# A change to a kernel

A Trainium2 kernel in raw Bass. Each change is traced through the code before it is run; then its result is given, and at the end why.

## The inputs

From the reference program:

~~~python
kernel_name = 'mk_perceiver_d2_seqx_r2_e4c3b0'
~~~

The reference program's inputs, by name, type and shape:

~~~text
x: float32 [1, 512, 512]
ctx_1024: float32 [1, 8192, 512]
mask_BxS2_bk0: bool [1, 8192]
mask_Bx1xSxS2_ik1: int32 [1, 1, 512, 8192]
L0_xattn_Wq: float32 [512, 512]
L0_xattn_bq: float32 [512]
L0_xattn_Wkv: float32 [1024, 512]
L0_xattn_bkv: float32 [1024]
L0_xattn_qn_w: float32 [32]
L0_xattn_qn_b: float32 [32]
L0_xattn_kn_w: float32 [32]
L0_xattn_kn_b: float32 [32]
L0_xattn_Wo: float32 [512, 512]
L0_xattn_bo: float32 [512]
L0_attn_w_qkv: float32 [512, 1536]
L0_attn_b_qkv: float32 [1536]
L0_attn_w_out: float32 [512, 512]
L0_attn_b_out: float32 [512]
L0_ffn_router: float32 [512, 8]
L0_ffn_W1: float32 [8, 512, 2048]
L0_ffn_W2: float32 [8, 2048, 512]
L1_xattn_Wq: float32 [512, 512]
L1_xattn_bq: float32 [512]
L1_xattn_Wk: float32 [512, 512]
L1_xattn_bk: float32 [512]
L1_xattn_Wv: float32 [512, 512]
L1_xattn_bv: float32 [512]
L1_xattn_Wo: float32 [512, 512]
L1_xattn_bo: float32 [512]
L1_attn_cantor_coords: float32 [1024]
L1_attn_Wq: float32 [512, 512]
L1_attn_Wk: float32 [512, 512]
L1_attn_Wv: float32 [512, 512]
L1_attn_Wo: float32 [512, 512]
L1_attn_bo: float32 [512]
L1_ffn_Wg: float32 [512, 8]
L1_ffn_W1: float32 [8, 512, 1024]
L1_ffn_W2: float32 [8, 1024, 512]
~~~

## The kernel

This version passes the check below. Parts that the changes do not touch are left out, as marked.

~~~python
from contextlib import ExitStack
import numpy as np
import concourse.bass as bass
from concourse import mybir
F32 = mybir.dt.float32
BF16 = mybir.dt.bfloat16
I32 = mybir.dt.int32
U8 = mybir.dt.uint8
ALU = mybir.AluOpType
ACT = mybir.ActivationFunctionType
AX = mybir.AxisListType
P = 128
D = 512
T = 512
NQ = T // P
DC = D // P
# ... lines 17 to 72 left out
class Attention:
    def __init__(self, name, wq, wk, wv, wo, bo, fixed=None, count=None, norm=False, row_mask=False,
# ... lines 75 to 78 left out
        self.norm = norm
        self.row_mask = row_mask
# ... lines 81 to 84 left out
        if fixed is not None:
# ... lines 86 to 89 left out
        self.order = list(range(KT_))[::-1] if fixed == 0 else list(range(KT_))
        self.bq, self.bk, self.bv = [f"{name}_b{x}" if name != "L1a" else "zero" for x in "qkv"]
class Chip:
    pass
def blocks_to_do(eng, m, L):
    if L.fixed is not None:
        return 1
    return eng.value_load(m.CTL[0:1, L.count:L.count + 1], min_val=0, max_val=NB)
UNWAITED = []
def wait_alone(eng, sem, value):
    eng.wait_ge(sem, value)
    eng.sem_inc(UNWAITED[0], 1)
def to_raise(m, loops, further={}):
# ... lines 103 to 105 left out
    m.raises += [(sem, 1 + further.get(sem, 0)) for sem in fresh]
    return 1
def raise_all(nc, m):
# ... lines 109 to 111 left out
    for sem, amount in raises:
        nc.gpsimd.sem_inc(sem, amount)
def one(j):
    return slice(j, j + 1) if isinstance(j, int) else bass.ds(j, 1)
def first_iterations(nc, i):
    return nc.s_assert_within(i, 0, NB // 4 - 1, skip_runtime_bounds_check_because="inside If(i < NB // 4)")
def active_loop(eng, n, body, also=None):
    with eng.Fori(0, NB // 4) as group:
        with eng.If(group * 4 < n):
            with eng.Fori(0, 4) as j:
# ... lines 122 to 124 left out
                if also is not None:
                    also(i)
def over_blocks(eng, L, n, body):
    if L.fixed is not None:
# ... lines 129 to 131 left out
def active_blocks(nc, m, tag, count):
# ... lines 133 to 136 left out
    class Parts:
# ... lines 138 to 149 left out
        def vector(dve):
# ... lines 151 to 164 left out
            v.tensor_scalar(LST, m.ramp[0:NB, 1:NB + 1], POS, F, ALU.is_equal, ALU.mult).then_inc(steps_done, 1)
# ... lines 166 to 169 left out
        def tensor(pe):
# ... lines 171 to 176 left out
            t.matmul(m.bank[3][0:1, 1:1 + NB], m.index[0:NB, 0:1], LST, start=True, stop=True).then_inc(products_done, 1)
    return Parts
def unmasked_blocks(nc, m, tag, unmasked, count):
    steps_done, products_done = m.sem(tag + "_dve"), m.sem(tag + "_pe")
    F, POS, LST, RF = m.small[0:NB, 80:81], m.small[0:NB, 82:83], m.small[0:NB, 84:84 + NB], m.small[:, 116:120]
    class Parts:
        listed, listed_at = steps_done, 12
        @staticmethod
        def vector(dve):
# ... lines 186 to 195 left out
            v.tensor_scalar(m.RN[:, :], m.RA[:, :], NEG, None, ALU.mult).then_inc(steps_done, 1)
            v.tensor_scalar(m.RNROW[:, :], m.RAROW[:, :], NEG, None, ALU.mult).then_inc(steps_done, 1)
# ... lines 198 to 202 left out
            v.tensor_scalar(LST, m.ramp[0:NB, 1:NB + 1], POS, F, ALU.is_equal, ALU.mult).then_inc(steps_done, 1)
# ... lines 204 to 207 left out
        def tensor(pe):
# ... lines 209 to 223 left out
            t.matmul(m.bank[3][0:1, 1:1 + NB], m.index[0:NB, 0:1], LST, start=True, stop=True).then_inc(products_done, 1)
    return Parts
def normalised_rows(nc, m, tag):
    steps_done, std_ready, transposed, copied = m.sem(tag + "_ln"), m.sem(tag + "_ln_sqrt"), m.sem(tag + "_ln_tr"), m.sem(tag + "_ln_xnt")
    ST, MV, SD = m.small[:, 0:24], m.small[:, 24:32], m.small[:, 32:36]
    class Parts:
        ready = copied
        @staticmethod
        def vector(dve):
# ... lines 233 to 243 left out
            for t in range(NQ):
                v.tensor_scalar(m.XN[:, t, :], m.X[:, t, :], MV[:, 2 * t:2 * t + 1], SD[:, t:t + 1],
                                ALU.subtract, ALU.mult).then_inc(steps_done, 1)
# ... lines 247 to 269 left out
def normalised_tiles(nc, m, n, turned):
# ... lines 271 to 273 left out
    class Parts:
        ready = copied
        @staticmethod
        def vector(dve, q):
# ... lines 278 to 286 left out
            v.tensor_scalar(m.XN[:, q, :], m.X[:, q, :], MV[:, 2 * q:2 * q + 1], SD[:, q:q + 1],
                            ALU.subtract, ALU.mult).then_inc(steps_done, 1)
# ... lines 289 to 306 left out
def centre(dve, v, W, MW, centred, x):
    Wg = W[:, :, x * P:(x + 1) * P].rearrange("p c (h f) -> p c h f", f=HD)
    mean = MW[:, DC * G * x:DC * G * (x + 1)].rearrange("p (c h) -> p c h", h=G)
    v.tensor_reduce(mean, Wg, AX.X, ALU.add).then_inc(centred, 1)
    dve.wait_ge(centred, 3 * x + 1)
    v.tensor_scalar(mean, mean, 1.0 / HD, None, ALU.mult).then_inc(centred, 1)
    dve.wait_ge(centred, 3 * x + 2)
    v.tensor_tensor(Wg, Wg, mean.unsqueeze(3).to_broadcast([P, DC, G, HD]), ALU.subtract).then_inc(centred, 1)
def rows(g, n=HD):
    return slice(HD * g, HD * g + n)
def row_maxima(nc, m, L):
    n = L.name + "_max"
    dyn, norm = L.fixed is None, L.norm
    N = normalised_rows(nc, m, n) if dyn and not L.keys_begun else None
    U = unmasked_blocks(nc, m, n + "_blocks", m.UNMASKED[:, :, :], L.lists) if L.lists is not None else None
    S = active_blocks(nc, m, n + "_active", L.count) if L.first else None
    keys_centred = m.sem(n + "_wk_centred", norm)
    whole = dyn and not L.row_mask
    counting = norm
    wq_loaded, wv_loaded = m.sem(n + "_wq", norm), m.sem(n + "_wv", not L.keys_begun)
    steps_done, centred = m.sem(n + "_dve"), m.sem(n + "_centred", norm)
    q_projected, q_read = m.sem(n + "_qproj"), m.sem(n + "_qread")
    biases_read, query_ready = (m.sem(n + x, norm) for x in ("_bmean", "_qfull"))
    q_variance, q_root, q_inverse, q_spread, q_scaled = (m.sem(n + x, norm) for x in ("_qvar", "_qroot", "_qrstd", "_qspread", "_qscaled"))
    zeroed, slots_cleared, slots_zeroed = m.sem(n + "_zeroed", dyn), m.sem(n + "_slots", L.fixed == 0), m.sem(n + "_parts_zero")
    if not dyn:
        m.bias_loaded = m.sem(n + "_parts")
    m.fresh = []
    context_loaded, values_context = m.sem(n + "_ctx", dyn), m.sem(n + "_ctxv", dyn)
    mask_loaded, k_projected, k_read = m.sem(n + "_mask"), m.sem(n + "_kproj"), m.sem(n + "_kread")
    v_projected, v_read = m.sem(n + "_vproj"), m.sem(n + "_vread")
    scores_ready, scores_taken, bias_ready = m.sem(n + "_scores"), m.sem(n + "_taken"), m.sem(n + "_bias", dyn)
    squared, inverse_ready, keys_final = m.sem(n + "_sq", norm), m.sem(n + "_rstd", norm), m.sem(n + "_kfull", dyn)
    maxima_done, mask_summed = m.sem(n + "_block", whole), m.sem(n + "_summed", L.row_mask)
    first_context = [m.sem(f"{n}_ctx_first{d}", norm) for d in range(DC)]
    values_stored = [m.sem(f"{n}_vstored{kb}", dyn) for kb in range(KT_)]
    keys_stored = [m.sem(f"{n}_kstored{c}", dyn) for c in range(DC)]
    count_loaded, counted = [m.sem(f"{n}_count_mask{u}", counting) for u in range(4)], m.sem(n + "_counted", counting)
    NS = DC * NQ
    QF = m.QF
    KSRC, VSRC = (m.CT, m.CTV) if dyn else (m.XNT, m.XNT)
    NK = DC + 1 if norm else DC
    values_list = [("v", kb, d) for kb in range(KT_) for d in range(DC)]
    beside, beside_last = ([("k", c, d) for c in range(DC) for d in range(DC)] + values_list), values_list
    if not dyn:
        beside_last = [(x, c, d) for c in range(1, DC) for x in "kq" for d in range(DC)] + values_list
    def after_quad(k, todo, first=0):
        k, n = k - first, NS - first
        return todo[k * len(todo) // n:(k + 1) * len(todo) // n] if k >= 0 else []
    VAR_AFTER, INVERSE_AFTER, SPREAD_AFTER = 8, (9, 10), 11
    order = list(range(NS))
    if norm:
        order.insert(SPREAD_AFTER + 1, "spread")
    NPAIR = 2 * len(order)
    PRE = 2 if norm else 0
    begun = L.keys_begun
    further = {sem: 16 for sem in values_stored}
    if norm:
        further[context_loaded] = 16
    if begun:
        further.update({mask_loaded: 16, context_loaded: 16, k_projected: DC, k_read: DC, keys_final: DC})
    B = to_raise(m, dyn, further)
    def first_pair(i):
        return i * NPAIR + PRE + B
    def chunk_scored(i, c):
        return first_pair(i) + 2 * (order.index(c * NQ + NQ - 1) + 1)
    def spread_pair(i):
        return first_pair(i) + 2 * order.index("spread")
    def value_bank(kb):
        return m.bank[7 - kb % 2] if dyn else m.bank[6 + kb % 2]
    def block_of(eng, j):
        at = slice(L.count + 1 + j, L.count + 2 + j) if isinstance(j, int) else bass.ds(j + (L.count + 1), 1)
        return bass.ds(eng.value_load(m.CTL[0:1, at], min_val=0, max_val=NB - 1), 1)
    class Parts:
        @staticmethod
        def sync(sp):
            if S:
                sp.wait_ge(S.listed, S.listed_at)
            nb = blocks_to_do(sp, m, L)
            def load_context(j, t, sem):
                sp.dma_start(t[:, :, :], m.d["ctx"][block_of(sp, j)].rearrange("a p c k -> (a p) c k")).then_inc(sem, 16)
            def load_mask(j):
                b = block_of(sp, j)
                if L.row_mask:
                    sp.dma_start(m.MI[:, :, :], m.d["mask_q"][b].rearrange("a p t k -> (a p) t k")).then_inc(mask_loaded, 16)
                else:
                    sp.dma_start(m.KMW[:, :], m.d["keymask"][b].to_broadcast([P, KB // 4])).then_inc(mask_loaded, 16)
            def keep_keys(j, c):
                wait_alone(sp, keys_final, j * DC + c + 1 + B)
                sp.dma_start(m.KSAVE[one(j), :, c, :].rearrange("a p n -> (a p) n"), m.KF[:, c, :]).then_inc(keys_stored[c], 16)
# ... lines 397 to 399 left out
            if dyn and not begun:
# ... lines 401 to 405 left out
            if dyn and not begun:
                load_mask(0)
            for t, src, sem in ((m.WQ, L.wq, wq_loaded), (m.WV, L.wv, wv_loaded)):
                if not begun and (dyn or t is m.WV):
                    sp.dma_start(t[:, :, :], m.d[src].rearrange("(c p) n -> p c n", p=P)).then_inc(sem, 16)
            if not dyn:
                sp.dma_start(m.MB[:, :, :], m.d["biases"][L.fixed, 0]).then_inc(mask_loaded, 16)
# ... lines 413 to 416 left out
                    sp.dma_start(m.XS[:, :], m.d["zeros"].to_broadcast(list(m.XS.shape))).then_inc(slots_cleared, 16)
                    sp.wait_ge(slots_cleared, 16)
                return nb
            sp.wait_ge(k_projected, DC + B)
            with sp.If(nb > 1):
                load_context(1, m.CT, context_loaded)
            if begun:
                with sp.If(nb < 2):
                    load_context(0, m.CT, context_loaded)
            sp.wait_ge(q_projected, DC)
            load_context(0, m.CTV, values_context)
            for c in range(DC):
                keep_keys(0, c)
            def load_counted(i):
                with sp.If(i < NB // 4):
                    i4 = first_iterations(nc, i)
                    wait_alone(sp, counted, i * 4 * NQ + B)
                    for u in range(4):
                        sp.dma_start(m.COUNT[u], m.d["mask_q"][bass.ds(i4 * 4 + u, 1)].rearrange("a p t k -> (a p) t k")).then_inc(count_loaded[u], 16)
            def body(i):
# ... lines 437 to 443 stand in the diff
                        load_context(i + 2, m.CT, context_loaded)
                    keep_values(i, 0)
                    keep_values(i, 1)
                    for c in range(DC - 1):
                        keep_keys(i + 1, c)
                    keep_values(i, 2)
                    keep_values(i, 3)
                    with sp.If(i + 2 < nb):
                        load_context(i + 1, m.CTV, values_context)
                    keep_keys(i + 1, DC - 1)
            def count_rest(i):
                with sp.If(i >= nb):
                    load_counted(i)
            active_loop(sp, nb, body, count_rest if counting else None)
            for sem in values_stored + keys_stored:
                wait_alone(sp, sem, nb * 16 + B)
            return nb
        @staticmethod
        def tensor(pe):
            if S:
                S.tensor(pe)
            t = nc.tensor
            def project_keys(j, x, d):
                bank = m.bank[6 + x % 2] if dyn else m.bank[6]
                if x == 0 and norm and isinstance(j, int):
                    pe.wait_ge(first_context[d], 16 + B)
                if d == 0:
                    if x == 0 and dyn and not (norm and isinstance(j, int)):
                        pe.wait_ge(context_loaded, j * 16 + 16 + B)
                        if not isinstance(j, int):
                            pe.wait_ge(v_read, (j - 1) * KT_ + B)
                    if dyn:
                        pe.wait_ge(k_read, j * NK + max(0, x - 1) + B)
                    elif x:
                        pe.wait_ge(k_read, x)
                n0 = T // 2 if x == 0 and not dyn else 0
# ... lines 480 to 482 left out
            def project_queries(c, d):
# ... lines 484 to 488 left out
                n0 = T // 2 if c == 0 and not dyn else (NQ - 1) * P if c < 2 and begun else 0
# ... lines 490 to 492 left out
            def variances(j):
                pe.wait_ge(k_read, j * NK + DC - 1 + B)
# ... lines 495 to 498 left out
            def project_values(i, kb, d, keys_before, tokens):
                if d == 0:
                    if kb == 0:
                        if tokens is m.CTV and dyn:
                            pe.wait_ge(values_context, i * 16 + 16 + B)
                        if tokens is m.CT:
# ... lines 505 to 507 left out
                        pe.wait_ge(k_read, keys_before * NK - (NK - DC) + B)
                    elif kb == 1:
                        if dyn:
                            pe.wait_ge(k_read, keys_before * NK + B)
# ... lines 512 to 518 left out
            def spread(j, before, at):
                pe.wait_ge(inverse_ready, j * 4 + 4 + B)
                for half in range(2):
                    pe.wait_ge(scores_taken, before + max(0, 2 * at - 2 + half))
                    for e in range(2):
                        c = 2 * half + e
                        last = t.matmul(m.pair[(2 * at + half) % 3][:, e, :], m.head_rows[rows(c), :], m.RSTD[rows(c), :],
                                        start=True, stop=True)
                    last.then_inc(scores_ready, 1)
            def quad(i, at, k):
                c, q = k // NQ, k % NQ
                k0, k1 = L.keys_of[q]
                if q == 0:
                    pe.wait_ge(query_ready if norm else q_read, c + 1)
                    pe.wait_ge(keys_final if dyn else k_read, i * DC + c + 1 + B)
                for half in range(2):
                    pe.wait_ge(scores_taken, first_pair(i) + max(0, 2 * at - 2 + half))
                    for e in range(2):
                        g = 2 * half + e
                        last = t.matmul(m.pair[(2 * at + half) % 3][:, e, k0:k1], QF[rows(g), c, q * P:(q + 1) * P],
                                        m.KF[rows(g), c, k0:k1], start=True, stop=not whole)
                    if not whole:
                        last.then_inc(scores_ready, 1)
                if not whole:
                    return
                if k == 0:
                    pe.wait_ge(bias_ready, i + 1 + B)
                for half in range(2):
                    for e in range(2):
                        g = 2 * half + e
                        last = t.matmul(m.pair[(2 * at + half) % 3][:, e, :], m.PICK[rows(g, 4), :], m.KEYROW[rows(g, 4), :],
                                        start=False, stop=True)
                    last.then_inc(scores_ready, 1)
# ... lines 552 to 554 left out
            def scores(i, ahead):
                for at, k in enumerate(order if ahead else range(NS)):
                    if k == "spread":
                        spread(i + 1, first_pair(i), at)
# ... lines 559 to 608 left out
            if not begun:
# ... lines 610 to 618 left out
            if norm:
                pe.wait_ge(inverse_ready, 4 + B)
                for half in range(2):
                    for e in range(2):
                        c = 2 * half + e
                        last = t.matmul(m.pair[1 + half][:, e, :], m.head_rows[rows(c), :], m.RSTD[rows(c), :], start=True, stop=True)
                    last.then_inc(scores_ready, 1)
                pe.wait_ge(k_read, NK + B)
# ... lines 627 to 630 left out
            else:
                pe.wait_ge(centred, 3 * DC)
                project_queries(3, 0)
                pe.wait_ge(scores_taken, PRE + B)
# ... lines 635 to 639 left out
            if not begun:
# ... lines 641 to 645 left out
            def body(i):
                with pe.If(i + 1 < nb):
                    scores(i, True)
                with pe.If(i + 1 >= nb):
                    if begun:
# ... lines 651 to 656 left out
        def scalar(act, at_last):
# ... lines 658 to 666 left out
            def keys(j, c):
                if dyn:
                    act.wait_ge(keys_final, j * DC + B)
                act.wait_ge(k_projected, j * NK + c + 1 + B)
# ... lines 671 to 674 left out
                a.activation((m.KW if dyn else m.KF)[:, c, :], bank, ACT.Identity, bias=b).then_inc(k_read, 1)
            def key_roots(j):
                act.wait_ge(k_projected, j * NK + DC + 1 + B)
                a.activation(m.RSTD, m.bank[6], ACT.Sqrt, bias=m.EPS[:, :]).then_inc(k_read, 1)
            def finish_keys(j, c, free):
                act.wait_ge(scores_taken, (B if free is None else spread_pair(free)) + c // 2 + 1)
                act.wait_ge(keys_stored[c], j * 16 + B)
                if free is not None:
                    act.wait_ge(scores_ready, chunk_scored(free, c))
                a.activation(m.KF[:, c, :], m.KW[:, c, :], ACT.Identity, bias=m.vec("kn_b")[:, 0:1],
                             scale=m.vec("kn_w")[:, 0:1]).then_inc(keys_final, 1)
# ... lines 686 to 714 left out
            if not begun:
                act.wait_ge(steps_done, 6)
                keys(0, 0)
                N.root(act)
                for c in range(1, DC - 1):
                    keys(0, c)
                N.copies(act)
                keys(0, DC - 1)
                key_roots(0)
                squared_query(0)
                squared_query(1)
                query_roots(0)
                finish_keys(0, 0, None)
                finish_keys(0, 1, None)
                finish_keys(0, 2, None)
                squared_query(2)
                finish_keys(0, 3, None)
                finish_query(0)
                finish_query(1)
                squared_query(3)
                query_roots(2)
# ... lines 736 to 743 stand in the diff
                    masked(i)
                def count_one(u):
                    if counting:
                        with act.If(i < NB // 4):
                            count(first_iterations(nc, i), u)
                with act.If(i + 1 < nb):
                    keys(i + 1, 0)
                    keys(i + 1, 1)
                    count_one(0)
                    keys(i + 1, 2)
                    count_one(1)
                    keys(i + 1, 3)
                    if norm:
                        key_roots(i + 1)
                    count_one(2)
                    values(i, 0)
                    values(i, 1)
                    if norm:
                        for c in range(DC - 1):
                            finish_keys(i + 1, c, i)
# ... lines 764 to 775 left out
                with act.If(i >= nb):
                    with act.If(i < NB // 4):
                        for u in range(4):
                            count(first_iterations(nc, i), u)
            active_loop(act, nb, body, count_four if counting else None)
            return nb
        @staticmethod
        def gpsimd(pool):
            g = nc.gpsimd
            if S:
                pool.wait_ge(q_projected, DC)
            g.memset(m.NMX, 0.0).then_inc(slots_zeroed, 1)
            pool.wait_ge(slots_zeroed, 1)
            g.memset(m.NMX.rearrange("p (a w) -> p a w", w=HD)[:, :, 3:4], 1.0).then_inc(slots_zeroed, 1)
            if not dyn:
                return 1
            if begun:
                pool.wait_ge(scores_taken, 2 + PRE + B)
            for c in range(DC):
                g.memset(m.PSUMS[c], 0.0).then_inc(zeroed, 1)
            g.memset(m.OACC[:, :, :], 0.0).then_inc(zeroed, 1)
# ... lines 797 to 816 stand in the diff
        def vector(dve, at_last):
            if S:
                S.vector(dve)
            nb = blocks_to_do(dve, m, L)
            v = nc.vector
            def invert(j, part):
                dve.wait_ge(k_read, j * NK + DC + 1 + B)
                s = m.RSTD[:, P * part:P * part + P]
                v.reciprocal(s, s).then_inc(inverse_ready, 1)
            def scale(before, at):
                for half in range(2):
# ... lines 828 to 841 stand in the diff
                dve.wait_ge(mask_loaded, i * 16 + 16 + B)
                v.tensor_scalar(m.KEYROW, m.KM[:, 0:KB], m.mask_factor, m.mask_offset, ALU.mult, ALU.add).then_inc(bias_ready, 1)
            def scale_query(c):
                dve.wait_ge(q_spread, c + 1)
# ... lines 846 to 854 stand in the diff
                    dve.wait_ge(bias_ready, i + 1 + B)
                else:
                    dve.wait_ge(mask_loaded, 16)
                for at, k in enumerate(order if ahead else range(NS)):
                    if k == "spread":
                        scale(first_pair(i), at)
                        continue
                    c, q = k // NQ, k % NQ
                    k0, k1 = L.keys_of[q]
                    for half in range(2):
                        h = G * c + 2 * half
                        at_pair = first_pair(i) + 2 * at + half
                        pair = m.pair[(2 * at + half) % 3]
                        if whole:
# ... lines 869 to 874 stand in the diff
                        for e in range(2):
                            mx = m.MX[:, H * q + h + e:H * q + h + e + 1]
                            last = v.tensor_tensor_reduce(m.JUNK[:, 2 * half + e, k0:k1], pair[:, e, k0:k1], bias, 1.0, mx,
                                                          ALU.add, ALU.max, mx)
                        last.then_inc(scores_taken, 1)
                    if norm and k == 0:
                        with dve.If(i < 1):
                            scale_query(2)
                            scale_query(3)
                    if ahead and norm and k in INVERSE_AFTER:
                        for part in range(2):
                            invert(i + 1, 2 * INVERSE_AFTER.index(k) + part)
                if whole:
                    dve.wait_ge(scores_taken, first_pair(i) + 2 * (len(order) if ahead else NS))
                    v.tensor_tensor(m.MX[:, :], m.MX[:, :], m.MXW[:, :], ALU.max).then_inc(maxima_done, 1)
                    wait_alone(dve, maxima_done, i + 1 + B)
            v.memset(m.MX[:, :], LOWEST).then_inc(steps_done, 1)
            if norm:
                v.memset(m.EPS[:, :], 1e-6).then_inc(steps_done, 1)
                dve.wait_ge(S.vectors, 16)
                for b in ("qn_w", "qn_b"):
                    v.tensor_scalar(m.vec(b), m.vec(b), SCALE, None, ALU.mult).then_inc(steps_done, 1)
# ... lines 897 to 899 left out
            elif not dyn:
                v.tensor_scalar(m.vec(L.bq), m.vec(L.bq), SCALE, None, ALU.mult).then_inc(steps_done, 1)
            else:
                v.tensor_scalar(m.RAROWS[:, :], m.RAROW[:, :], SCALE, None, ALU.mult).then_inc(steps_done, 1)
            if not dyn:
# ... lines 905 to 908 left out
                dve.wait_ge(scores_taken, 2 * NS)
                return nb
            if not begun:
# ... lines 912 to 920 left out
            if norm:
                for part in range(4):
                    invert(0, part)
                def invert_query(first):
                    dve.wait_ge(q_root, first + 2 + first // 2 + 1)
                    s = m.RSTDQ[HD * first:HD * (first + 2), :]
                    v.reciprocal(s, s).then_inc(q_inverse, 1)
                for half in range(2):
                    dve.wait_ge(scores_ready, B + half + 1)
                    s = m.KW[:, 2 * half:2 * half + 2, :]
                    v.tensor_tensor(s, s, m.pair[1 + half], ALU.mult).then_inc(scores_taken, 1)
                invert_query(0)
                scale_query(0)
                scale_query(1)
                key_bias(0)
                invert_query(2)
            else:
                dve.wait_ge(steps_done, 2)
                for c in range(DC):
                    dve.wait_ge(q_projected, c + 1)
# ... lines 941 to 947 stand in the diff
                    return
                with dve.If(i + 1 < nb):
                    maxima(i, True)
                with dve.If(i + 1 >= nb):
                    maxima(i, False)
                    at_last(dve)
            active_loop(dve, nb, body)
            if not whole:
                wait_alone(dve, scores_taken, first_pair(nb))
            return nb
    A = Chip()
    A.parts = Parts
    A.slots_zeroed, A.zeroed, A.context_loaded = slots_zeroed, zeroed, context_loaded
    A.v_projected, A.v_read, A.mask_summed, A.bias_ready = v_projected, v_read, mask_summed, bias_ready
    A.B, A.slots_cleared = B, slots_cleared
    A.first_loads = S.first_loads if S else None
    return A
def shifts(nc, m, L, A):
    n = L.name
    steps_done, transposed, summed, flags_written = (
        m.sem(n + x, used) for x, used in (("_shift_dve", True), ("_shift_tr", True), ("_shift_sums", L.row_mask), ("_shift_flags", L.row_mask)))
    even_written, odd_written = m.sem(n + "_shift_even"), m.sem(n + "_shift_odd")
    R = m.small[:, 0:64]
    parts = m.NMX.rearrange("p (a w) -> p a w", w=HD)
    class Parts:
        flags, flags_at = flags_written, 3
        @staticmethod
        def ready(pe, c):
            pe.wait_ge(odd_written if c % 2 else even_written, c // 2 + 1)
        @staticmethod
        def vector(dve):
            v = nc.vector
            dve.wait_ge(A.slots_zeroed, 2)
            v.tensor_scalar(parts[:, :, 0], m.MX[:, :], -1.0, None, ALU.mult).then_inc(steps_done, 1)
            dve.wait_ge(steps_done, 1)
            v.scalar_tensor_tensor(R, m.MX[:, :], -1.0, parts[:, :, 0], ALU.mult, ALU.subtract).then_inc(steps_done, 1)
# ... lines 984 to 1008 left out
        def tensor(pe, values_read, masks_summed):
            t = nc.tensor
            if L.row_mask:
                pe.wait_ge(steps_done, 1)
                pe.wait_ge(A.mask_summed, masks_summed)
                t.matmul(m.bank[0][0:1, 0:NQ * NB], m.ones[:, 0:1], m.SUMS[:, :, :], start=True, stop=True).then_inc(summed, 1)
            pe.wait_ge(steps_done, 4)
            pe.wait_ge(A.v_read, values_read)
# ... lines 1017 to 1022 left out
def project_out(nc, m, L, router_loaded, weights_loaded):
# ... lines 1024 to 1032 left out
    class Parts:
# ... lines 1034 to 1039 left out
        def tensor(pe, sum_taken, sums, added_up, additions):
# ... lines 1041 to 1048 left out
            for half in HALVES:
                pe.wait_ge(inverted, 1 + (half is HALVES[1]))
                for c in range(DC):
                    for g in range(G):
                        last = t.matmul(m.bank[SPREAD[c]][rows(g), half], m.chunk_rows[rows(g), rows(c)], INV[rows(g), half],
# ... lines 1054 to 1060 left out
            def logits(q):
                if router_loaded is None:
# ... lines 1063 to 1069 left out
            if router_loaded is not None:
# ... lines 1071 to 1086 left out
            if weights_loaded is not None:
# ... lines 1088 to 1091 left out
            if weights_loaded is not None:
# ... lines 1093 to 1113 left out
        def vector(dve):
            v = nc.vector
            dve.wait_ge(denominators, 1)
            for half in HALVES:
                v.reciprocal(INV[:, half], m.bank[0][:, half]).then_inc(inverted, 1)
            for c in range(DC):
                dve.wait_ge(spread, DC + c + 1)
                v.tensor_tensor(m.OACC[:, c, :], m.OACC[:, c, :], m.bank[SPREAD[c]], ALU.mult).then_inc(normalised, 1)
# ... lines 1122 to 1127 left out
            if router_loaded is not None:
                dve.wait_ge(logits_done, NQ)
    return Parts
def weighted_values(nc, m, L, weights, A):
    M = shifts(nc, m, L, A)
# ... lines 1133 to 1135 left out
    dyn = L.fixed is None
    mask_loaded, bias_ready, sum_zeroed = m.sem(n + "_mask", dyn), m.sem(n + "_bias", dyn), m.sem(n + "_zeroed", L.fixed == 1)
    scores_ready, exp_ready, product_done, sum_taken, added_up = (m.sem(n + x) for x in ("_scores", "_exp", "_product", "_psum", "_acc"))
    keys_loaded = [m.sem(f"{n}_keys{c}", dyn) for c in range(DC)]
    steps = [(c, k) for c in range(DC) for k in range(KT_)]
    NS = len(steps)
    kt = L.order
    whole = dyn and not L.row_mask
    NROW = 4 if whole else 3
    B = to_raise(m, dyn, {product_done: NP - 1, sum_taken: NP - 1, added_up: 1})
    BP, BA = (B + NP - 1, B + 1) if dyn else (0, 0)
    O = project_out(nc, m, L, *((None, next_loaded) if dyn else (next_loaded, None)))
    def tile_free(i, s):
        return i * NS + s - NP + 1 + BP if dyn else max(0, s - NP + 1)
    class Parts:
        @staticmethod
        def sync(sp, nb):
            def load_mask(at):
                b = sp.value_load(m.CTL[0:1, bass.ds(at + L.count, 1)], min_val=0, max_val=NB - 1)
                if L.row_mask:
                    sp.dma_start(m.MI[:, :, :], m.d["mask_k"][bass.ds(b, 1)].rearrange("a p t k -> (a p) t k")).then_inc(mask_loaded, 16)
                else:
                    sp.dma_start(m.KMW[:, :], m.d["keymask"][bass.ds(b, 1)].to_broadcast([P, KB // 4])).then_inc(mask_loaded, 16)
            def load_keys(block, c):
                sp.dma_start(m.KF[:, c, :], m.KSAVE[one(block), :, c, :].rearrange("a p n -> (a p) n")).then_inc(keys_loaded[c], 16)
                sp.dma_start(m.V[:, :, c * P:(c + 1) * P],
# ... lines 1162 to 1168 stand in the diff
                if L.row_mask:
                    sp.wait_ge(product_done, KT_ + BP)
            else:
                sp.wait_ge(A.v_projected, KT_)
            O.load_output_weights(sp)
            for to, src in weights:
                sp.dma_start(to[:, :, :], m.d[src].rearrange("(c p) n -> p c n", p=P)).then_inc(next_loaded, 16)
            if L.fixed == 0:
                sp.dma_start(m.YS[:, :], m.d["zeros"].to_broadcast(list(m.YS.shape))).then_inc(slots_cleared, 16)
                sp.wait_ge(slots_cleared, 16)
            if not dyn:
                sp.wait_ge(next_loaded, 16 * len(weights))
                return
            def body(i):
                with sp.If(i + 1 < nb):
                    wait_alone(sp, bias_ready, i * KT_ + KT_ + B)
                    load_mask(i + 1)
                    for c in range(DC):
                        wait_alone(sp, product_done, i * NS + (c + 1) * KT_ + BP)
                        load_keys(i, c)
# ... lines 1189 to 1191 left out
        def tensor(pe, nb):
# ... lines 1193 to 1207 left out
            def scores(i, s, flag):
                c, k = steps[s]
                q0, q1 = L.queries_of[kt[k]]
                if c == 0 and dyn:
                    pe.wait_ge(bias_ready, i * KT_ + k + 1 + B)
# ... lines 1213 to 1230 left out
                for g in range(G):
                    if not biases and g % 2 == 0:
                        pe.wait_ge(exp_ready, i * (2 * NS) + max(0, 2 * s - 2 + g // 2) + B)
                    t.matmul(out(g), m.KF[rows(g), c, ks], m.QF[rows(g), c, q0:q1], start=not biases, stop=False)
                if L.row_mask:
# ... lines 1236 to 1239 left out
                for g in range(G):
                    last = t.matmul(out(g), stationary[rows(g, NROW), :], m.SHIFT[rows(g, NROW), c, q0:q1], start=False, stop=True)
                    if g % 2:
                        last.then_inc(scores_ready, 1)
            def masked(i):
                if not L.row_mask:
                    return None
                return pe.value_load(m.CTL[0:1, slice(C_M, C_M + 1) if isinstance(i, int) else bass.ds(i + C_M, 1)], min_val=0, max_val=1)
# ... lines 1248 to 1256 left out
            M.tensor(pe, nb * KT_ + A.B, nb * NQ + A.B)
            if not dyn:
                pe.wait_ge(m.bias_loaded, 16 * BIAS_PARTS[L.fixed])
            if L.row_mask:
# ... lines 1261 to 1274 left out
        def scalar(act, nb):
            a = nc.scalar
            def exponentials(i, s):
# ... lines 1278 to 1281 left out
                for half in range(2):
                    act.wait_ge(scores_ready, (i * NS + s) * 2 + half + 1 + B)
                    a.activation(m.PE_[:, s % NP, 2 * half:2 * half + 2, q0:q1], m.pair[(2 * s + half) % 3][:, :, q0:q1],
# ... lines 1285 to 1295 left out
        def vector(dve, nb):
            v = nc.vector
            def bias(i, kb):
                dve.wait_ge(mask_loaded, i * 16 + 16 * L.row_mask + B)
                if L.row_mask:
                    v.scalar_tensor_tensor(m.MBK[:, kb, :], m.MI[:, kb, :], 1.0, m.RNROW[:, :],
                                           ALU.is_equal, ALU.mult).then_inc(bias_ready, 1)
                else:
                    ks = slice(kb * P, (kb + 1) * P)
                    v.tensor_scalar(m.KEYROW[:, ks], m.KM[:, ks], m.mask_factor, m.mask_offset,
                                    ALU.mult, ALU.add).then_inc(bias_ready, 1)
# ... lines 1307 to 1336 left out
            if L.row_mask:
                M.vector_flags(dve, nb)
            M.vector_copies(dve)
            if dyn:
                for kb in range(1, KT_):
                    bias(0, kb)
                dve.wait_ge(A.zeroed, DC + 1)
# ... lines 1344 to 1349 left out
def attention(nc, m, L, weights, then=None):
    A = row_maxima(nc, m, L)
    W = weighted_values(nc, m, L, weights, A)
    counts_free = m.sem(L.name + "_left", then is not None)
# ... lines 1354 to 1356 left out
    first, second, third = A.parts, W.parts, then(A, W) if then else None
    if A.first_loads:
        A.first_loads(nc.sync)
    raise_all(nc, m)
    if third:
        nc.gpsimd.sem_inc(counts_free, 1)
# ... lines 1363 to 1392 left out
def mixture(nc, m, tag, w1, w2, F, RS, probs, relu2, A, W, following=None, result=None):
# ... lines 1394 to 1406 left out
    unstored = 16 if result is not None else 0
    B = to_raise(m, True, {output_stored: unstored})
# ... lines 1409 to 1435 left out
    XE = m.KF[:, :, :].rearrange("p c n -> p (c n)")[:, 0:DC * RS].rearrange("p (c n) -> p c n", n=RS)
# ... lines 1437 to 1448 left out
    class Parts:
        @staticmethod
        def vector(dve):
# ... lines 1452 to 1458 left out
            if probs:
# ... lines 1460 to 1465 left out
                do(v.tensor_tensor(r3(LG), r3(LG), bc(AA), ALU.mult))
# ... lines 1467 to 1469 left out
            v.tensor_tensor(TIED, rivals[:, :, :, 0:E - 1], own[:, :, :, 0:E - 1], ALU.is_equal).then_inc(steps_done, 1)
            do(v.tensor_tensor(ABOVE, rivals, own, ALU.is_gt))
            do(v.tensor_tensor(TIED, TIED, earlier, ALU.mult))
# ... lines 1473 to 1478 left out
            for k in range(2):
                do(v.tensor_tensor(T2, LG, ONE[k], ALU.mult))
# ... lines 1481 to 1484 left out
            def one_hot(e, q):
                do(v.tensor_scalar(HOT[:, e, q, :], m.wide_ramp[:, 0:RS], RK[:, E * q + e:E * q + e + 1],
                                   SM[:, E * q + e:E * q + e + 1], ALU.is_equal, ALU.mult))
# ... lines 1488 to 1507 left out
            do(v.tensor_scalar(T1[:, 0:E], m.bank[3][:, E:2 * E], float(RS), float(RS * (E - 1)), ALU.mult, ALU.add))
# ... lines 1509 to 1517 left out
            do(v.scalar_tensor_tensor(r3(RK), ramp8, float(RS), r3(RK), ALU.mult, ALU.add))
            do(v.scalar_tensor_tensor(T1[:, 0:E], m.ramp[:, 0:E], -float(RS), T1[:, 0:E], ALU.mult, ALU.add))
            do(v.tensor_tensor(r3(T2), r3(T2), T1[:, 0:E].unsqueeze(1).to_broadcast([P, NQ, E]), ALU.mult))
            do(v.tensor_tensor(RK, RK, T2, ALU.add))
            for k in range(2):
                do(v.tensor_tensor(T2, RK, ONE[k], ALU.mult))
# ... lines 1524 to 1526 left out
            if probs:
# ... lines 1528 to 1530 left out
                do(v.tensor_tensor(GW[:, :, 0], MM[0], BB, ALU.mult))
                do(v.tensor_tensor(GW[:, :, 1], MM[1], BB, ALU.mult))
            else:
# ... lines 1534 to 1537 left out
                do(v.tensor_tensor(GW[:, :, 1], AA, BB, ALU.mult))
            def shares_of_last():
                do(v.tensor_scalar(LB, LB, float(RS), float(RS * (E - 1)), ALU.mult, ALU.add))
                do(v.tensor_scalar(REL, m.GS[:, :], LB, None, ALU.subtract))
                for q in range(NQ):
                    j = 2 * q
                    do(v.tensor_scalar(SHARE[:, q * P:(q + 1) * P], m.ramp[:, :], REL[:, j:j + 1], m.GW[:, j:j + 1],
                                       ALU.is_equal, ALU.mult))
                    do(v.tensor_scalar(SHARE1, m.ramp[:, :], REL[:, j + 1:j + 2], m.GW[:, j + 1:j + 2],
                                       ALU.is_equal, ALU.mult))
                    do(v.tensor_tensor(SHARE[:, q * P:(q + 1) * P], SHARE[:, q * P:(q + 1) * P], SHARE1, ALU.add))
                do(v.scalar_tensor_tensor(m.GW[:, :], REL, 0.0, m.GW[:, :], ALU.is_lt, ALU.mult))
                m.mark["shared"] = m.steps
            def add_gathered(q):
                for k in range(2):
# ... lines 1553 to 1556 left out
                    v.scalar_tensor_tensor(m.X[:, q, :], GY[:, j, :], m.GW[:, j:j + 1], m.X[:, q, :],
                                           ALU.mult, ALU.add).then_inc(x_added, 1)
            nr = dve.value_load(m.CTL[0:1, C_NR:C_NR + 1], min_val=0, max_val=NR)
            with dve.Fori(0, NR) as i:
                with dve.If(i < nr):
                    for k in range(NF):
                        out = HS[:, 4 * k:4 * k + 4, :].rearrange("p (a b) n -> p a (b n)", a=2)
                        ex = EX[:, k % 2]
                        if relu2:
# ... lines 1566 to 1568 left out
                            v.tensor_tensor(out, ex, ex, ALU.mult).then_inc(hidden_copied, 1)
                        else:
                            dve.wait_ge(activated, i * NF + k + 1 + B)
                            v.tensor_tensor(out, ex, hidden[k % 2], ALU.mult).then_inc(hidden_copied, 1)
# ... lines 1573 to 1575 left out
                    if result is not None:
# ... lines 1577 to 1589 left out
            if result is not None:
# ... lines 1591 to 1595 left out
        def sync(sp):
# ... lines 1597 to 1605 left out
            if following:
                b = bass.ds(sp.value_load(m.CTL[0:1, following.count + 1:following.count + 2], min_val=0, max_val=NB - 1), 1)
                sp.dma_start(KSRC[:, :, :], m.d["ctx"][b].rearrange("a p c k -> (a p) c k")).then_inc(next_loaded, 16)
                for t, src in ((m.WK, following.wk), (m.WQ, following.wq), (m.WV, following.wv)):
                    if t is m.WV:
# ... lines 1611 to 1624 left out
            if following:
                b = bass.ds(sp.value_load(m.CTL[0:1, following.count + 1:following.count + 2], min_val=0, max_val=NB - 1), 1)
                sp.wait_ge(next_keys, DC)
                sp.dma_start(m.MI[:, :, :], m.d["mask_q"][b].rearrange("a p t k -> (a p) t k")).then_inc(next_loaded, 16)
                sp.wait_ge(next_loaded, 80)
            if result is not None:
# ... lines 1631 to 1635 left out
        def gpsimd(pool):
            pool.wait_ge(steps_done, m.mark["slots"])
            if W.cleared:
                pool.wait_ge(A.slots_cleared, 16)
# ... lines 1640 to 1656 left out
        def scalar(act):
# ... lines 1658 to 1668 left out
            with act.Fori(0, NR) as i:
                with act.If(i < nr):
# ... lines 1671 to 1682 left out
                    if result is not None:
# ... lines 1684 to 1692 left out
                    if result is None:
# ... lines 1694 to 1700 left out
            if following:
                act.wait_ge(tokens_copied, nr + B)
                for c in range(DC):
                    act.wait_ge(next_keys, c + 1)
                    nc.scalar.activation(m.KF[:, c, :], m.bank[NEXT[c]], ACT.Identity,
# ... lines 1706 to 1716 left out
        def tensor(pe):
# ... lines 1718 to 1755 left out
            with pe.Fori(0, NR) as i:
                with pe.If(i < nr):
# ... lines 1758 to 1770 left out
                    with pe.If(i >= 1):
                        with pe.If(i + 1 < nr):
                            transposes(i + 1)
                        if result is not None:
# ... lines 1775 to 1794 left out
                    if result is not None:
# ... lines 1796 to 1827 left out
def build(nc, d, out):
    with ExitStack() as ctx:
# ... lines 1830 to 1835 left out
        def sem(name, used=True):
            if not used:
                return None
            m.open_sems.append(nc.alloc_semaphore(name=name))
            m.fresh.append(m.open_sems[-1])
            return m.open_sems[-1]
        def layer_done():
            m.left_sems, m.open_sems = m.open_sems, []
        m.sem = sem
# ... lines 1845 to 1847 left out
        m.KF, m.CT, m.V = sb("KF", [P, DC, KB]), sb("CT", [P, DC, KB]), sb("V", [P, KT_, D])
# ... lines 1849 to 1853 left out
        m.KW, m.SQ = (big(k).rearrange("p (c n) -> p c n", c=DC) for k in (0, 1))
# ... lines 1855 to 1865 left out
        m.MI, m.MB = m.MASK[:, 0].bitcast(I32), m.MASK[:, 1]
# ... lines 1867 to 1877 left out
        m.RA, m.RN, m.WR = sb("RA", [P, NQ]), sb("RN", [P, NQ]), sb("WR", [P, DC, E])
# ... lines 1879 to 1884 left out
        m.ident, m.gmean, m.before, m.upto, m.ones, m.ramp, m.rows, m.chunk_cols, m.head_cols, m.head_rows, m.chunk_rows = (
            tiles[k] for k in CONST)
        at = CONST.index("ramp")
        m.wide_ramp = m.CON[:, at:at + 2, :].rearrange("p k n -> p (k n)")[:, 0:P + HD]
        m.fold, m.index, m.pick = m.rows[:, HD:2 * HD], m.rows[:, 2 * HD:2 * HD + 1], m.rows[:, 2 * HD + 1:2 * HD + 2]
        m.earlier = m.rows[:, 2 * HD + 4:2 * HD + 4 + E * (E - 1)]
        m.mask_factor, m.mask_offset = m.rows[:, 2 * HD + 2:2 * HD + 3], m.rows[:, 2 * HD + 3:2 * HD + 4]
        m.vec = lambda name: m.VT[:, VEC.index(name), :]
# ... lines 1893 to 1898 left out
        UNWAITED[:] = [nc.alloc_semaphore(name="unwaited")]
# ... lines 1900 to 1902 left out
        L1x = Attention("L1x", "L1x_wq", "L1x_wk", "L1x_wv", "L1x_wo", 2, count=C_N1, row_mask=True, keys_begun=True)
        def first_mixture(A, W):
            return mixture(nc, m, "L0f", "L0f_w1", "L0f_w2", 2048, P + HD, False, False, A, W, following=L1x)
# ... lines 1906 to 1910 left out
        def second_mixture(A, W):
            return mixture(nc, m, "L1f", "L1f_w1", "L1f_w2", 1024, P, True, True, A, W, result=out)
# ... lines 1913 to 1961 left out
~~~

## The check

Each version is built for the chip and then run in the instruction-level simulator with its race detector on. The run must end, and the outputs must be finite and agree with the reference within bounds. A version can fail by a data race, a semaphore race, a deadlock, NaN or inf, wrong values, a read of memory that it has not written, or a refusal by the build. The simulator fills memory that was never written with NaN and refuses most reads of bytes that still belong to an earlier tile. The race detector takes semaphore waits and drains, with what follows from them, as order. Queue order serves between TensorE's matmuls and transposes, except in the row-tile case below; on another engine it does not order a compute instruction's write after an earlier compute instruction's read, whatever the distance. It also counts as data races, when nothing orders them, two engines on one PSUM bank and 32-partition quadrant, reads included; two matmuls from different row tiles of one tiling mode into one bank and quadrant; and two Pool instructions in which different Q7 cores both read or both write the same 16 partitions, the cores being counted from each operand's start partition. A wait on an engine's compute instruction covers its earlier compute instructions. Most reads of SBUF or PSUM bytes last written under another tensor's name are refused, padding included.

## Change 1, to the kernel above

~~~diff
--- before.py
+++ after.py
@@ -437,7 +437,7 @@
                 if counting:
                     load_counted(i)
                 with sp.If(i + 1 < nb):
-                    wait_alone(sp, bias_ready, i + 1 + B)
+                    wait_alone(sp, bias_ready, (i + 1) * (NQ if L.row_mask else 1) + B)
                     load_mask(i + 1)
                     wait_alone(sp, k_projected, i * NK + NK + DC + B)
                     with sp.If(i + 2 < nb):
@@ -736,8 +736,8 @@
                 finish_query(2)
                 finish_query(3)
             def masked(i):
-                act.wait_ge(bias_ready, i + 1 + B)
                 for q in range(NQ):
+                    act.wait_ge(bias_ready, i * NQ + q + 1 + B)
                     a.activation(m.SQ[:, q, :], m.MB[:, q, :], ACT.Copy, accum_out=m.SUMS[:, q, one(i)]).then_inc(mask_summed, 1)
             def body(i):
                 if L.row_mask:
@@ -797,20 +797,30 @@
             if S:
                 pool.wait_ge(S.listed, S.listed_at)
             nb = blocks_to_do(pool, m, L)
-            def copy_keys(j, free):
+            def copy_keys(j, free, c):
+                pool.wait_ge(k_read, j * NK + c + 1 + B)
+                pool.wait_ge(keys_stored[c], j * 16 + B)
+                if free is not None:
+                    pool.wait_ge(scores_ready, chunk_scored(free, c))
+                pool.sem_inc(UNWAITED[0], 1)
+                g.tensor_copy(m.KF[:, c, :], m.KW[:, c, :]).then_inc(keys_final, 1)
+            def row_bias(j, free, q):
+                if q == 0:
+                    pool.wait_ge(mask_loaded, j * 16 + 16 + B)
+                pool.wait_ge(mask_summed, free * NQ + q + 1 + B)
+                wait_alone(pool, scores_taken, first_pair(free) + 2 * (order.index((DC - 1) * NQ + q) + 1))
+                g.tensor_scalar(m.MB[:, q, :], m.MI[:, q, :], 1.0, m.RN[:, q:q + 1], ALU.is_equal, ALU.mult).then_inc(bias_ready, 1)
+            if not norm and not begun:
                 for c in range(DC):
-                    pool.wait_ge(k_read, j * NK + c + 1 + B)
-                    pool.wait_ge(keys_stored[c], j * 16 + B)
-                    if free is not None:
-                        pool.wait_ge(scores_ready, chunk_scored(free, c))
-                    pool.sem_inc(UNWAITED[0], 1)
-                    g.tensor_copy(m.KF[:, c, :], m.KW[:, c, :]).then_inc(keys_final, 1)
-            if not norm and not begun:
-                copy_keys(0, None)
+                    copy_keys(0, None, c)
             if not norm:
                 def body(i):
                     with pool.If(i + 1 < nb):
-                        copy_keys(i + 1, i)
+                        for c in range(DC - 1):
+                            copy_keys(i + 1, i, c)
+                        for q in range(NQ if L.row_mask else 0):
+                            row_bias(i + 1, i, q)
+                        copy_keys(i + 1, i, DC - 1)
                 active_loop(pool, nb, body)
             return nb
         @staticmethod
@@ -828,14 +838,10 @@
                     dve.wait_ge(scores_ready, before + 2 * at + half + 1)
                     s = m.KW[:, 2 * half:2 * half + 2, :]
                     v.tensor_tensor(s, s, m.pair[(2 * at + half) % 3], ALU.mult).then_inc(scores_taken, 1)
-            def row_bias(i):
-                if not isinstance(i, int):
-                    dve.wait_ge(scores_taken, first_pair(i))
-                    dve.wait_ge(mask_summed, i * NQ + B)
-                dve.wait_ge(mask_loaded, i * 16 + 16 + B)
+            def first_row_bias():
+                dve.wait_ge(mask_loaded, 16 + B)
                 for q in range(NQ):
-                    last = v.tensor_scalar(m.MB[:, q, :], m.MI[:, q, :], 1.0, m.RN[:, q:q + 1], ALU.is_equal, ALU.mult)
-                last.then_inc(bias_ready, 1)
+                    v.tensor_scalar(m.MB[:, q, :], m.MI[:, q, :], 1.0, m.RN[:, q:q + 1], ALU.is_equal, ALU.mult).then_inc(bias_ready, 1)
             def key_bias(i):
                 if not isinstance(i, int):
                     dve.wait_ge(scores_taken, first_pair(i))
@@ -846,9 +852,7 @@
                 v.tensor_tensor(QF[:, c, :], QF[:, c, :], m.bank[2 + c], ALU.mult).then_inc(q_scaled, 1)
             def maxima(i, ahead):
                 if L.row_mask:
-                    with dve.If(i >= 1):
-                        row_bias(i)
-                    dve.wait_ge(bias_ready, i + 1 + B)
+                    pass
                 elif dyn:
                     with dve.If(i >= 1):
                         key_bias(i)
@@ -869,6 +873,8 @@
                             dve.wait_ge(scores_ready, at_pair + 1)
                             v.tensor_reduce(m.MXW[:, H * q + h:H * q + h + 2], pair, AX.X, ALU.max).then_inc(scores_taken, 1)
                             continue
+                        if L.row_mask and c == 0 and half == 0:
+                            dve.wait_ge(bias_ready, i * NQ + q + 1 + B)
                         dve.wait_ge(scores_taken, first_pair(i) + max(0, 2 * at + half - 1))
                         wait_alone(dve, scores_ready, at_pair + 1)
                         bias = m.MB[:, q, k0:k1]
@@ -941,7 +947,7 @@
                     v.scalar_tensor_tensor(QF[:, c, :], m.bank[c % 2], m.vec(L.bq)[:, c:c + 1],
                                            m.RAROWS[:, :], ALU.add, ALU.mult).then_inc(q_read, 1)
                     if c == 1:
-                        row_bias(0)
+                        first_row_bias()
             def body(i):
                 if not norm:
                     maxima(i, True)
@@ -1162,7 +1168,7 @@
                              m.VSAVE[one(block), :, :, c * P:(c + 1) * P].rearrange("a p k n -> (a p) k n")).then_inc(keys_loaded[c], 16)
             if dyn:
                 if L.row_mask:
-                    wait_alone(sp, A.bias_ready, nb + A.B)
+                    wait_alone(sp, A.bias_ready, nb * NQ + A.B)
                     load_mask(nb)
                 wait_alone(sp, A.context_loaded, nb * 16 + A.B)
                 wait_alone(sp, A.v_projected, nb * KT_ + A.B)
~~~

### Trace

1. Hunks in the diff's order.
- Sync body: the wait before `load_mask(i + 1)` becomes `bias_ready >= (i+1)*NQ + B` under a row mask. It touches MI.
- ACT `masked`: a `bias_ready` wait per tile q. It touches MB, SQ and SUMS.
- Pool: `copy_keys` is taken per chunk, and a new `row_bias` reads MI and RN, writes MB and increments `bias_ready`. It sits between chunks 2 and 3.
- DVE: `row_bias` shrinks to `first_row_bias`, with four increments.
- DVE `maxima`: the row-mask preamble goes.
- DVE inner loop: a `bias_ready` wait at c == 0, half == 0.
- The call in the query loop is renamed.
- `weighted_values` sync waits for `nb*NQ + A.B`.

2. Constants. L1x has `row_mask=True, keys_begun=True`, no norm and a dynamic count, so B = 1, PRE = 0, NK = 4, NQ = 4, NS = 16 and NPAIR = 32. `first_pair(i)` is 32i + 1. `mask_loaded` is raised by 17 (1 + 16), and `bias_ready` by 1.

3. `bias_ready` values. Block 0: DVE takes it from 1 to 5. Block 1: Pool takes it to 9. Block i ends at 4i + 5. The sync wait at body 0 is 4 + 1 = 5, all of block 0; at body 1 it is 9. The final wait is 4nb + 1, all blocks. Each equals the last read of MI that must precede the overwrite.

4. Two engines now raise one semaphore. Could Pool's first increment meet a wait meant for a DVE one? Pool's `row_bias(1, 0, 0)` waits `mask_loaded >= 16 + 16 + 1 = 33`. That DMA is issued by sync only after `bias_ready >= 5`, so all four DVE increments precede it. From then on Pool alone increments. The value of ACT's wait for q = 3 of block i was already reached before the mask DMA of block i+1 could be issued. Every increment is thus ordered behind the previous ones.

5. Pool's write of MB[:, q] against DVE's reads in block i. The last reads of tile q are at c = 3, index 12 + q, both halves. The wait is `first_pair(free) + 2*(order.index((DC-1)*NQ + q) + 1)`, which for i = 0, q = 0 is 1 + 26 = 27. The pair at = 12, half = 1 is the 26th, raising `scores_taken` from 1 to 27. For q = 3 it is 33, the whole block. The increment is on `last` after both values of e, so the e = 0 read is covered too.

6. The same write against ACT. `mask_summed >= free*NQ + q + 1 + B` is 2 for block 0, q = 0: raised value 1 plus ACT's first activation. For a middle trip i = 2, q = 2 it is 8 + 3 + 1 = 12, the eleventh activation. It matches.

7. New MB against its readers. DVE reads tile q first in block i at k = q (c = 0), half 0, and there waits `bias_ready >= 4i + q + 2`. Block 1, q = 0: 6, Pool's first increment. Later chunks and half 1 follow on the same engine after that wait. ACT's per-tile wait has the same value. Block 0 has DVE reading its own writes, with the same semaphore waited, so its pipeline hazard is closed.

8. MI and RN on Pool. The q = 0 wait on `mask_loaded` guards MI for all four q, since sync cannot reload until all four have incremented. RN is written by DVE in `unmasked_blocks`. Does Pool have an order after it? Pool's mask wait follows the sync wait on DVE's `first_row_bias`, later on DVE than that write, and a wait covers an engine's earlier instructions. RN is its own `sb` tensor.

9. Operand legality. MI, RN and MB are SBUF tensors. The PSUM prohibition for GpSimd does not touch them. All start at partition 0 as sliced, so core k keeps its own 16 partitions. The Trainium skill, in its GPSIMD reference, warns that consecutive Pool instructions are no barrier between cores; here no core reads another's partitions. The Trainium skill does not say whether `is_equal` with an int32 input is refused on Pool, so this remains a small residue.

10. Waits removed from DVE. `scores_taken >= first_pair(i)` is still made at at = 0, half = 0 through `first_pair(i) + max(0, -1)`, which orders MX and JUNK against the former block. `mask_summed` and `mask_loaded` protected only MB and MI, which DVE no longer writes or reads for i >= 1.

11. ACT writes SQ possibly earlier now. Could it meet another user? Formerly `masked(i)` already ran beside DVE's JUNK writes and Pool's KW copies for block i. KW is `big(0)`, SQ `big(1)`. Between ACT writes of SQ[:, q] in blocks i and i+1 lies the chain `mask_summed`, Pool, `bias_ready`. SUMS uses column i, distinct per block.

12. Deadlock. Pool body i: copies 0 to 2 of block i+1, biases, copy 3. The biases need the mask of i+1 (sync, start of body i), ACT `masked(i)` (start of body i) and DVE's pairs of block i. Sync reaches body i after `keep_keys(i, 3)`, which needs Pool's copy 3 of block i at the end of Pool body i-1. Those biases needed mask i, loaded at the start of sync body i-1. No circle. ACT's `keys(i+1, c)` waits `keys_final >= 4(i+1) + 1`, also from Pool body i-1, which needed `masked(i-1)`, already issued.

13. Does finishing block i need the delayed copy 3 of block i+1? PE's `quad(i, ...)` waits `keys_final` only up to `i*DC + c + 1 + B`. Sync puts `keep_keys(i + 1, DC - 1)` last, behind all four value stores and the CTV load. Nothing of block i sits behind it in the printed lines. KF chunk 3 keeps its waits on `k_read`, `keys_stored[3]` and `chunk_scored`.

14. Last trip. In body nb-1 Pool skips under `i + 1 < nb`. DVE and ACT need biases up to 4nb + 1, produced in Pool body nb-2, or by DVE when nb = 1. Sync's final 4nb + 1 is met.

15. Other layers. A norm layer never enters Pool's body. With no row mask, sync's factor is 1 and `key_bias` and its `i + 1 + B` wait stand, one increment per block as before. The fixed layers use `mask_loaded >= 16` in `maxima` and return from Pool early. Left-out lines with further `bias_ready` waits are not visible.

16. Weighing. No fault was found. The riskiest new access is Pool's write to MB[:, q] while block i is still in progress; it is closed by the `scores_taken` wait at 2*(13 + q) pairs together with `mask_summed`. The next risk, two producers of `bias_ready`, closes through the mask DMA. A small chance remains for a build rule on Pool or an unseen waiter. The forecast is a pass.

Verdict before the run: it passes the check (chance of passing: 85 in 100).

### Result

The version failed with a semaphore race.

~~~text
SemaphoreRace: Activation (I-8273) waits for semaphore $167 L1x_max_bias >= 2, which can be met by Pool (I-5842) (incremented it to 1), DVE (I-5885) (incremented it to 2) and also by DVE (I-5885) (incremented it to 2), DVE (I-5886) (incremented it to 3), DVE (I-5887) (incremented it to 4), DVE (I-5888) (incremented it to 5): on hardware the wait may pass after either.
~~~

## Trying a fix

ACT's wait is `masked` at i = 0, q = 0: 0 + 0 + 1 + B = 2. The message gives two ways to meet it: Pool I-5842 (to 1) with DVE I-5885 (to 2), or DVE I-5885 to I-5888 without that raise; two of those increments already make 2. I-5842 fits `raise_all`. `first_row_bias` waits only `mask_loaded >= 17`, which the begun layer's raise of 1 + 16 meets. `bias_ready` is created later than `mask_loaded`, so its raise likely follows on Pool and that wait does not cover it. Formerly block 0 gave one increment, so 2 needed the raise. The change's `.then_inc(bias_ready, 1)` on every tile set the race off. DVE's increments must follow the raise. Waiting in `first_row_bias` protects ACT's and DVE's partial waits alike.

~~~diff
--- before.py
+++ after.py
@@ -840,4 +840,5 @@
                     v.tensor_tensor(s, s, m.pair[(2 * at + half) % 3], ALU.mult).then_inc(scores_taken, 1)
             def first_row_bias():
+                dve.wait_ge(bias_ready, B)
                 dve.wait_ge(mask_loaded, 16 + B)
                 for q in range(NQ):
~~~

Only the raise can meet DVE's wait for 1, since DVE's increments follow it and Pool's later ones follow the mask load behind `bias_ready >= 5`. ACT's waits for 2 to 5 then count the raise and DVE's increments in order. Pool raises before its loop, so no circle arises. The new waits on `mask_summed` and `scores_taken` are on Pool, which itself raised both. A hidden data race on MB, or an unseen waiter, remains possible. Chance of passing: 84 in 100.

The patched version passed the check.

The run confirms that ordering DVE's four increments behind the raise removes the race; the patched version was not run on a chip. The patch cures it at the source, with one wait. It gives up only DVE's freedom to write the first biases before the raise. "DVE's increments must follow the raise" is too strong: waiting in block 0 for 5, which needs the raise, would serve too, losing the per-tile overlap there.

## Why change 1 failed

For a wait for at least a count where every increment adds one, as here, an increment outside the counted set is safe only when ordered after the wait or after those of the increments counted that the waiting engine did not already know to have landed. The initial raise was ordered after neither. Before the change the wait needed every increment of block 0, which protected these lines. The code's arithmetic shows no chip harm from this pair: a missing raise makes ACT wait for one more DVE increment, never one fewer. Only the checker objects (not run on a chip).

The trace in hindsight. Step 4 went wrong. It asked whether Pool's `row_bias` could meet a wait meant for DVE, and ended "Every increment is thus ordered behind the previous ones". Pool's other increment, the initial raise, was left out. Step 3 had already assumed it: "DVE takes it from 1 to 5". Nothing was quoted that puts the raise before DVE.

The printed `m.raises += [(sem, 1 + further.get(sem, 0)) for sem in fresh]` and `nc.gpsimd.sem_inc(sem, amount)` name the amount and the engine. Block 0's waits for 3 and 4 were open in the same way as the one reported; only 5 needs all.

Step 2 computed that `mask_loaded` is raised by 17, but did not ask what DVE's wait for that value orders. Step 7 checked the value of the per-tile waits and named Pool's increment for block 1, but did not ask which increments supply block 0's values; step 16 repeated step 4's closure. The mask DMA does order Pool's later `row_bias` increments; it says nothing of the raise.

To carry over. When one increment per block is split into several on a semaphore that another engine also raises at the start, check each intermediate wait: if the waiting engine neither made the raise itself nor has already waited for it, the new increments alone can reach the count and the raise is ordered neither after the wait nor after those increments, order the raise before them, as the patched version does with one wait on the incrementing engine, wait for a count that needs the raise too, or give them a semaphore of their own.
